# A change to a kernel

A Trainium2 kernel in raw Bass. Each change is traced through the code before it is run; then its result is given, and at the end why.

## The inputs

From the reference program:

~~~python
kernel_name = 'mk_adaln_d2_jaxref_r8_28c836'
~~~

The reference program's inputs, by name, type and shape:

~~~text
L0_attn_x: float32 [8, 256, 128]
L0_attn_w_qkv: float32 [384, 128]
L0_attn_w_gated: float32 [128, 128]
L0_attn_w_proj: float32 [128, 128]
L0_attn_gn_weight: float32 [128]
L0_attn_gn_bias: float32 [128]
L0_ffn_Wg: float32 [128, 8]
L0_ffn_W1: float32 [8, 128, 512]
L0_ffn_b1: float32 [8, 512]
L0_ffn_W2: float32 [8, 512, 128]
L0_ffn_b2: float32 [8, 128]
L0_c: float32 [8, 128]
L0_wmod: float32 [128, 768]
L1_attn_Wq: float32 [128, 128]
L1_attn_Wk: float32 [128, 128]
L1_attn_Wv: float32 [128, 128]
L1_attn_Wo: float32 [128, 128]
L1_ffn_router_w: float32 [8, 128]
L1_ffn_router_b: float32 [8]
L1_ffn_gate_w: float32 [8, 512, 128]
L1_ffn_up_w: float32 [8, 512, 128]
L1_ffn_down_w: float32 [8, 128, 512]
L1_c: float32 [8, 128]
L1_wmod: float32 [128, 768]
~~~

## The kernel

This version passes the check below. Parts that the changes do not touch are left out, as marked.

~~~python
from contextlib import ExitStack
import numpy as np
import concourse.bass as bass
from concourse import mybir
F32 = mybir.dt.float32
BF16 = mybir.dt.bfloat16
I32 = mybir.dt.int32
U32 = mybir.dt.uint32
ALU = mybir.AluOpType
ACT = mybir.ActivationFunctionType
AX_X = mybir.AxisListType.X
P = 128
NB, T, C = 8, 256, 128
H, HD = 16, 8
E, F = 8, 512
TOK = NB * T
NT = TOK // P
KT = T // P
FK = F // P
CHOICES = 2
TILES = (CHOICES * TOK + E * (P - 1)) // P
RING = 4
PEEL = TILES % RING + RING
TURNS = (TILES - PEEL) // RING - 1
# ... lines 25 to 29 left out
STACKS = 4
TWO_ONES = float(np.array([0x3F803F80], np.uint32).view(np.float32)[0])
CONST_COLS = [("ident", P), ("causal", P), ("same_head", P),
              ("head_avg", P), ("before", P), ("iota", P), ("expert_id", P), ("restart", P),
              ("steps128", 16), ("trash", TILES), ("tile_id", 32), ("pid1", 1)]
# ... lines 35 to 39 left out
D_MAJOR = np.arange(C).reshape(H, HD).T.reshape(-1)
def shape_constants():
# ... lines 42 to 59 left out
    put("ident", np.eye(P))
    put("causal", p[:, None] <= p[None, :])
    put("same_head", h[:, None] == h[None, :])
    put("head_avg", (h[:, None] == h[None, :]) / HD)
    put("before", p[:, None] < p[None, :])
    put("iota", p[None, :])
    put("expert_id", (p // NT)[None, :])
    put("restart", (p % NT != 0)[None, :])
    put("steps128", (P * np.arange(16))[None, :])
    put("trash", CHOICES * TOK + 1 + P * np.arange(TILES)[None, :] + p[:, None])
    put("tile_id", np.arange(2 * NT)[None, :])
    put("pid1", (p + 1)[:, None])
    return out.astype(np.float32), rotary.astype(np.float32)
LAYER0_TOTAL = {
    **dict.fromkeys(("x_t_ps", "h_t", "v_ps", "x_mid", "out_ps", "w_out", "o_t", "h_mul",
# ... lines 75 to 81 stand in the diff
    "pv_": 4 * NB, "slot_ps": CHOICES * NT, "hot_lane": CHOICES * NT, "hot_vals": 2, "gb_bc": 16,
    **{f"mod_bc{r}": 16 * NB // 4 for r in range(4)},
    "h_stored": 16 * NB // 2, "parts_out": 16 * NB // 2, "stacked": 96 * NB // 2, "pair_in": 32 * NB // 2,
    "y_out": 64 * NB // 2, "y_in": 16 * NB // 2,
}
def exists(n):
    return not isinstance(n, int) or 0 <= n < TILES
def all_tiles(eng, step):
    for n in range(PEEL):
        step(n, n % RING, n // RING)
    with eng.Fori(0, TURNS) as i:
        for u in range(PEEL, PEEL + RING):
            step(i * RING + u, u % RING, i + u // RING)
    for n in range(TILES - RING, TILES):
        step(n, n % RING, n // RING)
def split_layer(name):
    for at in (-1, -3):
        for base in (name[:at], name[:at - 1]):
            if base in LAYER0_TOTAL and name[at] in "01":
                return base, int(name[at]), name[at:][1:]
    return name, 0, ""
class Named(dict):
# ... lines 104 to 109 left out
def at_least(eng, sem, count, base=0):
    if not isinstance(count, int) or count > 0:
        eng.wait_ge(sem, count + base)
def cnt(b):
    return max(0, min(b + 1, NB))
def adaln_layers(nc, ins, out):
    ctx = ExitStack()
    with ctx:
        def sb(name, shape, dt=F32):
            return ctx.enter_context(nc.sbuf_tensor(name, [P] + shape, dt))
# ... lines 120 to 122 left out
        sem = Named(lambda name: handle["%s%s" % split_layer(name)[::2]])
        base = Named(lambda name: LAYER0_TOTAL[split_layer(name)[0]] * split_layer(name)[1]
                     if split_layer(name)[0] in LAYER0_TOTAL else 0)
        X = sb("X", [NT, C])
# ... lines 127 to 129 left out
        mod_pad = sb("mod_pad", [P])
        mod_t = mod_pad[:, 0:2 * 6 * NB].rearrange("p (l k b) -> p l k b", l=2, k=6)
        mod_rows = sb("mod_rows", [C])
        ones = sb("ones", [P])
        ones_b = sb("ones_b", [P], BF16)
        before_b = sb("before_b", [P], BF16)
        iota_b = sb("iota_b", [P], BF16)
        ident_b = sb("ident_b", [P], BF16)
        half_neg = sb("half_neg", [2])
        w_qk = sb("w_qk", [2 * C])
        w_v = sb("w_v", [C])
        w_proj = sb("w_proj", [C])
        gn = sb("gn", [2])
        router_w = sb("router_w", [2, E])
        router_b = sb("router_b", [E])
# ... lines 145 to 151 stand in the diff
        var_eps = sb("var_eps", [2, KT])
        rstd = sb("rstd", [2, KT])
        xh = sb("xh", [2, 2, KT, C])
        h_t = sb("h_t", [2, T])
        h_tok = sb("h_tok", [2, KT, C])
        h2_t = sb("h2_t", [T])
        rot = sb("rot", [2, 2 * T])
        qk = sb("qk", [3, 2 * T])
        rest = sb("rest", [2, 2 * T])
        parts = sb("parts", [2, PARTS, 2 * T], BF16)
        stack_q = sb("stack_q", [STACKS, H * T], BF16)
        stack_k = sb("stack_k", [STACKS, H * T], BF16)
        V = sb("V", [5, KT, H * 9 + 24])
        probs = sb("probs", [4, 512])
        y_pad = sb("y_pad", [2, 4 * T])
# ... lines 167 to 175 left out
        mod_bc = sb("mod_bc", [4, 3 * C])
        gb_bc = sb("gb_bc", [NB, C])
        w_out = sb("w_out", [2, C])
# ... lines 179 to 182 left out
        logits = sb("logits", [E, NT])
# ... lines 184 to 190 left out
        picked_b = sb("picked_b", [E, NT], BF16)
        tiles_before_b = sb("tiles_before_b", [E, NT], BF16)
        total_b = sb("total_b", [E], BF16)
        over = sb("over", [E, 16])
        n_tiles = sb("n_tiles", [E])
        tile_end = sb("tile_end", [E])
        tile_start = sb("tile_start", [E])
# ... lines 198 to 203 left out
        tile_exp_f = sb("tile_exp_f", [TILES])
        tile_exp = sb("tile_exp", [TILES], I32)
        ident_lo = sb("ident_lo", [TILES])
        ident_all = sb("ident_all", [TILES])
        empty = sb("empty", [TILES])
        empty_at = sb("empty_at", [TILES])
        wrap = sb("wrap", [TILES])
        src_f = sb("src_f", [TILES])
        src_row = sb("src_row", [TILES], U32)
        dst_row = sb("dst_row", [TILES], U32)
        h_tmp = sb("h_tmp", [KT, C])
        gate_tmp = sb("gate_tmp", [3, 2 * 2, NB])
        neg_mask = sb("neg_mask", [P], BF16)
        def guests(host, host_dt, layout):
            axes = "abcd"[:len(host.shape) - 1]
            flat = host[(slice(None),) * len(host.shape)]
            if len(axes) > 1:
                flat = flat.rearrange(f"p {' '.join(axes)} -> p ({' '.join(axes)})")
            if host_dt == BF16:
                flat = flat.bitcast(F32)
            views, at = [], 0
            for shape, dt in layout:
                words = int(np.prod(shape)) // (2 if dt == BF16 else 1)
                v = flat[:, at:at + words]
                at += words
                v = v.bitcast(dt) if dt != F32 else v
                if len(shape) > 1:
                    names = [f"n{i}" for i in range(len(shape))]
                    v = v.rearrange(f"p ({' '.join(names)}) -> p {' '.join(names)}", **dict(zip(names, shape)))
                views.append(v)
            return views
        (mod_w,) = guests(stack_q[:, STACKS - 1, :], BF16, [([2, 6 * C], F32)])
        sgate, y_state = guests(stack_q[:, STACKS - 1, :], BF16, [([6, T], F32), ([3, P], F32)])
        (w_now,) = guests(stack_q[:, STACKS - 1, :], BF16, [([2, 2, F], F32)])
        hid_t, hid_g = guests(stack_k[:, STACKS - 1, :], BF16, [([2, F], F32)] * 2)
        rotary, w_qks, w_gate, state, k_tok = guests(
# ... lines 240 to 245 stand in the diff
        x_rows, y_rows, x_t, r_eq, r_idx, second, picked, upto = guests(
            probs, F32, [([RING, C], F32), ([RING, C], F32), ([2, P], F32)] + [([E, NT], F32)] * 5)
        B2, pick, place, place_c = guests(y_pad, F32, [([E, C], F32), ([CHOICES, E, NT], F32)] + [([E, NT], F32)] * 2)
        bank = [ctx.enter_context(nc.psum_tensor(f"bank{i}", [P, 512], F32)) for i in range(4)]
        pair = [ctx.enter_context(nc.psum_tensor(f"pair{i}", [P, 1024], F32)) for i in range(2)]
        P0, P1, P2, Y0 = bank
        HIDDEN = P1[:, :], P2[:, :]
        UP = Y0[:, :], pair[0][:, 0:512]
        Y_ROWS = pair[0][:, 512:512 + C], pair[1][:, 0:C]
        parts_d = dram("parts_d", [2, 2, PARTS, 2, HD, H * T], BF16)
        y_d = dram("y_d", [2, 2, HD + 1, H, T])
        den_d = dram("den_d", [2, H, T])
        max_d = dram("max_d", [2, 2 * H, T], BF16)
        mod_d = dram("mod_d", [P, C])
        h_d = [dram(f"h_d{l}", [TOK, C]) for l in range(2)]
        ye_d = [dram(f"ye_d{l}", [CHOICES * TOK + TILES * P, C]) for l in range(2)]
# ... lines 262 to 272 left out
        LAG = {0: dict(scores=2, back=4, route=5, last=6), 1: dict(scores=2, max_rows=3, probs=4, dens=5, back=6, route=7, last=7)}
# ... lines 274 to 279 left out
        def _(sp):
# ... lines 281 to 295 left out
            sp.dma_start(router_b[:, :], ins["router_b"].rearrange("(a e) -> a e", a=1).broadcast_to((P, E)))\
              .then_inc(sem["late_in"], 16)
            def store_h(l, b):
                sp.wait_ge(sem[f"h_tok{l}"], base[f"h_tok{l}"] + 2 * (b + 1))
                sp.dma_start(h_d[l][b * T:(b + 1) * T, :].rearrange("(k p) c -> p k c", p=P), h_tok[:, b % 2])\
                  .then_inc(sem[f"h_stored{l}_{b % 2}"], 16)
            def store_parts(l, b):
                sp.wait_ge(sem[f"part3_{l}"], base[f"part3_{l}"] + b + 1)
                d = parts_d[l, b % 2]
                at_least(sp, sem[f"stacked{l}_{b % 2}"], 96 * (b // 2), base[f"stacked{l}_{b % 2}"])
                sp.dma_start(d.rearrange("a s d (h t) -> (d h) (a s) t", t=T),
                             parts[:, b % 2, :, :].rearrange("p a (s t) -> p (a s) t", s=2))\
                  .then_inc(sem[f"parts_out{l}_{b % 2}"], 16)
            def load_stacks(l, b):
                d = parts_d[l, b % 2]
                sp.wait_ge(sem[f"parts_out{l}_{b % 2}"], base[f"parts_out{l}_{b % 2}"] + 16 * (b // 2 + 1))
                if l == 0 and b < STACKS - 1:
                    sp.wait_ge(sem[f"stack_q_set"], b + 1)
                    sp.wait_ge(sem[f"stack_k_set"], b + 1)
                if l == 1 and b == STACKS - 1:
                    sp.wait_ge(sem["stack_q_set"], STACKS)
                    sp.wait_ge(sem["stack_k_set"], STACKS)
# ... lines 318 to 323 left out
                for k_part, n in ((0, 3), (1, 2), (2, 1)):
                    sp.dma_start(stack_q[row:row + n * HD, r, :], d[0:n, 0]).then_inc(sem[f"stacked{l}_{b % 2}"], 16)
                    k_src = d[k_part:k_part + 1, 1]
                    sp.dma_start(stack_k[row:row + n * HD, r, :], k_src.broadcast_to((n, HD, H * T)) if n > 1 else k_src)\
                      .then_inc(sem[f"stacked{l}_{b % 2}"], 16)
                    row += n * HD
            def unpad_y(l, b):
# ... lines 331 to 336 left out
                for j in range(4):
                    dst = y_d[l, b % 2, 0:rows].rearrange("d (g j) t -> j d g t", j=4)[j]
                    src = y_pad[32 * j:32 * j + rows, b % 2, :]
                    sp.dma_start(dst, src.rearrange("d (g t) -> d g t", g=4)).then_inc(sem[f"y_out{l}_{b % 2}"], 16)
            def load_y(l, b):
                sp.wait_ge(sem[f"y_out{l}_{b % 2}"], base[f"y_out{l}_{b % 2}"] + 64 * (b // 2 + 1))
                at_least(sp, sem[f"o_t{l}"], cnt(b - 3), base[f"o_t{l}"])
                sp.dma_start(y_t[:, b % 3, :], y_d[l, b % 2, 0:HD].rearrange("d h t -> (d h) t"))\
                  .then_inc(sem[f"y_in{l}_{b % 2}"], 16)
# ... lines 346 to 365 left out
            def load_pair(l, b):
                if b == 0:
                    for r in range(RING):
                        sp.wait_ge(sem[f"scattered{r}_{l}"],
                                   base[f"scattered{r}_{l}"] + LAYER0_TOTAL[f"scattered{r}"])
                at_least(sp, sem[f"mixed{l}"], 2 * cnt(b - 2), base[f"mixed{l}"])
                src = ye_d[l][0:CHOICES * TOK, :].rearrange("(a b k p) c -> b p a k c", a=CHOICES, k=KT, p=P)[b]
                for a in range(CHOICES):
                    sp.dma_start(y_pair[:, b % 2, a], src[:, a]).then_inc(sem[f"pair_in{l}_{b % 2}"], 16)
# ... lines 375 to 377 left out
            def load_mod(l, b):
# ... lines 379 to 383 left out
                sp.dma_start(mod_bc[:, b % 4, :].rearrange("p (k c) -> p k c", k=3),
                             mod_of(l, slice(2, 5), b).broadcast_to((P, 3, C))).then_inc(sem[f"mod_bc{b % 4}_{l}"], 16)
            def load_gb(l):
                if l == 1:
                    sp.wait_ge(sem["mix3_0"], NB)
                sp.dma_start(gb_bc[:, :, :], mod_of(l, 5, slice(0, NB)).broadcast_to((P, NB, C))).then_inc(sem[f"gb_bc{l}"], 16)
# ... lines 390 to 446 left out
        def _(pe):
            def transpose_x(l, b):
# ... lines 449 to 451 left out
                for k in range(KT):
                    i = pe.transpose(P0[:, k * P:(k + 1) * P], xh[:, 0, b % 2, k], const("ident"))
                i.then_inc(sem[f"x_t_ps{l}"], 1)
            def project_qk(l, b):
# ... lines 456 to 458 left out
                for side in range(2):
                    i = pe.matmul(P0[:, side * T:(side + 1) * T], w_qk[:, side * C:(side + 1) * C], h_t[:, b % 2],
                                  start=True, stop=True)
                i.then_inc(sem[f"qk_ps{l}"], 1)
            def project_qks(b):
                at_least(pe, sem["gn_avg"], cnt(b - 4))
                for side in range(2):
                    i = pe.matmul(P1[:, side * T:(side + 1) * T], w_qks[:, side * C:(side + 1) * C], h_t[:, b % 2],
# ... lines 467 to 475 left out
            def retention_scores(b, g):
# ... lines 477 to 480 left out
                for n in range(8):
                    at = (8 * (g % 2) + n) * T + ch * P
                    i = pe.matmul(pair[g % 2][:, n * P:(n + 1) * P], stack_k[:, r, at:at + P], stack_q[:, r, at:at + P],
# ... lines 484 to 498 left out
            def keys_to_tokens(b):
# ... lines 500 to 502 left out
                pe.transpose(P1[:, 0:P], qk[:, b % 3, T:T + P], const("ident")).then_inc(sem["k_tok_ps"], 1)
            def key_value_state(b):
                pe.wait_ge(sem["k_tok"], b + 1)
                at_least(pe, sem["rot_a"], cnt(b + 2))
                v = V[:, b % 5, 0, 0:C].rearrange("p (h d) -> p d h", d=HD)
                pe.matmul(P0[:, 0:C], k_tok[:, :], v, start=True, stop=True).then_inc(sem["state_ps"], 1)
            def state_to_y(b):
                pe.wait_ge(sem["state"], b + 1)
                at_least(pe, sem["gated0"], cnt(b + 2))
                pe.matmul(P2[:, 0:P], state[:, :], qk[:, b % 3, P:T], start=True, stop=True).then_inc(sem["y_state_ps"], 1)
# ... lines 513 to 523 left out
            def transpose_h2(l, b):
                pe.wait_ge(sem[f"h_tok{l}"], base[f"h_tok{l}"] + 2 * (b + 1))
                for k in range(KT):
                    i = pe.transpose(P0[:, k * P:(k + 1) * P], h_tok[:, b % 2, k], const("ident"))
                i.then_inc(sem[f"h2_ps{l}"], 1)
            def route_logits(l, b):
# ... lines 530 to 532 left out
                for k in range(KT):
                    i = pe.matmul(P1[:, k * E:(k + 1) * E], h2_t[:, k * P:(k + 1) * P], router_w[:, l, :],
# ... lines 535 to 538 left out
            for l in range(2):
                for k in range(6):
                    i = pe.matmul(P2[:, (6 * l + k) * NB:(6 * l + k + 1) * NB], mod_w[:, l, k * C:(k + 1) * C],
# ... lines 542 to 597 left out
            def routing(l):
# ... lines 599 to 601 left out
                    pe.wait_ge(sem["bf16_consts"], 4)
                flat = lambda t: t[:, :, :].rearrange("p e i -> p (e i)")
                pe.matmul(P0[:, 0:P], before_b[:, :], flat(picked_b), start=True, stop=False)
                pe.matmul(P0[:, 0:P], ones_b[:, :], flat(tiles_before_b), start=False, stop=True)\
                  .then_inc(sem[f"ranks_ps{l}"], 1)
                pe.wait_ge(sem[f"total_b{l}"], base[f"total_b{l}"] + 1)
                pe.matmul(P1[:, 0:E], ones_b[:, :], total_b[:, :], start=True, stop=True).then_inc(sem[f"counts_ps{l}"], 1)
                pe.wait_ge(sem[f"hot_vals{l}"], base[f"hot_vals{l}"] + 2)
                for n in range(CHOICES * NT):
                    pe.wait_ge(sem[f"hot_lane{l}"], base[f"hot_lane{l}"] + n + 1)
                    pe.matmul(P2[:, 0:2 * TILES], hot_lane[:, n % 4, :], hot_vals[:, n].rearrange("p a j -> p (a j)"),
                              start=(n == 0), stop=(n == CHOICES * NT - 1)).then_inc(sem[f"slot_ps{l}"], 1)
            def expert_tiles(l):
                def transpose_rows(n, r, uses):
                    pe.wait_ge(sem[f"gathered{r}_{l}"], base[f"gathered{r}_{l}"] + 16 * (uses + 1))
# ... lines 617 to 623 stand in the diff
                            i = pe.matmul(banks[r % 2][:, k * P:(k + 1) * P], w_now[:, r % 2, which, k * P:(k + 1) * P],
# ... lines 625 to 635 stand in the diff
                    first(n, r)
                    if exists(n + 1):
# ... lines 638 to 645 stand in the diff
            routing(0)
            expert_tiles(0)
            half = [[pair[i][:, k * 512:(k + 1) * 512] for k in range(2)] for i in range(2)]
            def max_scores(b, g):
                ps = half[0][g % 2]
                if g == 0:
                    pe.wait_ge(sem[f"stacked1_{b % 2}"], base[f"stacked1_{b % 2}"] + 96 * (b // 2 + 1))
                at_least(pe, sem["maxed"], 12 * b + g - 1)
                r = b % STACKS
                if g < 4:
                    cells = [(4 * g + n, 0, P) for n in range(4)]
                else:
                    cells = [(2 * (g - 4) + n, P, T) for n in range(2)]
                for n, (h, t0, keys) in enumerate(cells):
                    i = pe.matmul(ps[:, n * keys:(n + 1) * keys], stack_q[0:MAX_ROW, r, h * T + t0:h * T + t0 + P],
# ... lines 661 to 663 left out
                for n, at in enumerate(diag_blocks):
                    i = pe.matmul(ps[:, at:at + P], ident_b[:, :], neg_mask[:, :], start=False, stop=(n == len(cells) - 1),
# ... lines 666 to 747 left out
        def _(ve):
            def norm_stats(l, which, b):
                tag = f"{l}_{which}"
                for k in range(KT):
                    ve.bn_stats(stats[:, which, k], X[:, b * KT + k, :]).then_inc(sem[f"stats{tag}"], 1)
                ve.wait_ge(sem[f"stats{tag}"], base[f"stats{tag}"] + 2 * (b + 1))
                for k in range(KT):
                    ve.bn_aggr(mv[:, which, k], stats[:, which, k]).then_inc(sem[f"mv{tag}"], 1)
                ve.wait_ge(sem[f"mv{tag}"], base[f"mv{tag}"] + 2 * (b + 1))
                ve.tensor_scalar(var_eps[:, which, :], mv[:, which, :, 1], EPS, None, ALU.add).then_inc(sem[f"var{tag}"], 1)
            def norm_apply(l, which, b):
                tag = f"{l}_{which}"
                ve.wait_ge(sem[f"rstd{tag}"], base[f"rstd{tag}"] + b + 1)
                if which == 0:
# ... lines 762 to 764 left out
                for k in range(KT):
                    ve.tensor_scalar(xh[:, which, b % 2, k], X[:, b * KT + k, :], mv[:, which, k, 0:1], rstd[:, which, k:k + 1],
                                     ALU.subtract, ALU.mult).then_inc(sem[f"xh{tag}"], 1)
            def read_logits(l, b):
                ve.wait_ge(sem[f"logits_ps{l}"], base[f"logits_ps{l}"] + b + 1)
                dst = logits[:, :, b * KT:(b + 1) * KT].rearrange("p e k -> p k e")
                src = P1[:, 0:KT * E].rearrange("p (k e) -> p k e", e=E)
                if l == 0:
                    ve.tensor_copy(dst, src).then_inc(sem[f"logits{l}"], 1)
                else:
                    ve.tensor_tensor(dst, src, router_b[:, :].unsqueeze(1).broadcast_to((P, KT, E)), ALU.add)\
                      .then_inc(sem[f"logits{l}"], 1)
            def add_to_x(l, b):
                ve.wait_ge(sem[f"out_ps{l}"], base[f"out_ps{l}"] + b + 1)
                xs = X[:, b * KT:(b + 1) * KT, :]
                ve.tensor_tensor(xs, P1[:, 0:T].rearrange("p (k c) -> p k c", k=KT), xs, ALU.add)\
# ... lines 781 to 789 left out
            def group_stats(b):
# ... lines 791 to 793 left out
                ve.tensor_tensor(y[:, P:T], y[:, P:T], y_state[:, b % 3, :], ALU.add).then_inc(sem["y_sum"], 1)
# ... lines 795 to 800 left out
                ve.scalar_tensor_tensor(out=gn_mv[:, 1:2], in0=gn_mv[:, 0:1], scalar=gn_mv[:, 0:1], in1=gn_mv[:, 1:2],
                                        op0=ALU.mult, op1=ALU.add).then_inc(sem["gn_sq"], 1)
            def group_var(b):
# ... lines 804 to 807 left out
                ve.tensor_scalar(gn_ve[:, 1:2], gn_ve[:, 0:1], -1.0, EPS, ALU.mult, ALU.add).then_inc(sem["gn_var"], 1)
# ... lines 809 to 820 left out
            def rotate(b):
# ... lines 822 to 825 left out
                ve.tensor_tensor(rot[:, 0], P0[:, :], rotary[:, 0], ALU.mult).then_inc(sem["rot_a"], 1)
                ve.wait_ge(sem["qks_ps"], b + 1)
                ve.tensor_tensor(rot[:, 1], P1[:, :], rotary[:, 1], ALU.mult).then_inc(sem["rot_b"], 1)
            def mask_state(b):
                ve.wait_ge(sem["state_ps"], b + 1)
                at_least(ve, sem["y_state_ps"], b)
                ve.tensor_tensor(state[:, :], P0[:, 0:C], const("same_head"), ALU.mult).then_inc(sem["state"], 1)
# ... lines 833 to 845 left out
            ve.tensor_scalar(ready[:, :, :, 1], raw[:, :, :, 1], 1.0, None, ALU.add).then_inc(sem["mod_t"], 1)
# ... lines 847 to 855 left out
            ve.tensor_tensor(ready[:, :, :, 2], pos, low, ALU.add).then_inc(sem["mod_t"], 1)
# ... lines 857 to 894 left out
            def routing(l):
# ... lines 896 to 901 left out
                over_e = lambda t: t.unsqueeze(1).broadcast_to((P, E, NT))
# ... lines 903 to 906 left out
                ids = const("expert_id").rearrange("p (e i) -> p e i", e=E)
                for choice, (src, top) in enumerate(((L, r_max), (second[:, :, :], r_max2))):
                    if choice == 1:
                        done(ve.scalar_tensor_tensor(out=second[:, :, :], in0=pick[:, 0], scalar=-BIG, in1=L,
                                                     op0=ALU.mult, op1=ALU.add))
                    done(ve.tensor_reduce(top[:, :], by_tile(src), AX_X, ALU.max))
                    done(ve.tensor_tensor(r_eq[:, :, :], src, over_e(top[:, :]), ALU.is_equal))
                    done(ve.scalar_tensor_tensor(out=r_idx[:, :, :], in0=r_eq[:, :, :], scalar=-64.0, in1=ids,
                                                 op0=ALU.mult, op1=ALU.add))
# ... lines 916 to 918 left out
                done(ve.tensor_tensor(picked[:, :, :], pick[:, 0], pick[:, 1], ALU.add))
                ve.tensor_copy(picked_b[:, :, :], picked[:, :, :]).then_inc(sem[f"picked_b{l}"], 1)
                flat = lambda t: t[:, :, :].rearrange("p e i -> p (e i)")
                done(ve.tensor_tensor_scan(flat(upto), const("restart"), flat(picked), 0.0, ALU.mult, ALU.add))
# ... lines 923 to 926 left out
                done(ve.tensor_tensor(over[:, :, :], P1[:, 0:E].unsqueeze(2).broadcast_to((P, E, 16)),
                                      const("steps128").unsqueeze(1).broadcast_to((P, E, 16)), ALU.is_gt))
                done(ve.tensor_reduce(n_tiles[:, :], over[:, :, :], AX_X, ALU.add))
                done(ve.tensor_tensor_scan(tile_end[:, :], ones[:, 0:E], n_tiles[:, :], 0.0, ALU.mult, ALU.add))
                done(ve.tensor_tensor(tile_start[:, :], tile_end[:, :], n_tiles[:, :], ALU.subtract))
                ve.wait_ge(sem[f"ranks_ps{l}"], base[f"ranks_ps{l}"] + 1)
                done(ve.scalar_tensor_tensor(out=place[:, :, :], in0=tile_start[:, :].unsqueeze(2).broadcast_to((P, E, NT)),
                                             scalar=float(P), in1=P0[:, 0:P].rearrange("p (e i) -> p e i", e=E),
                                             op0=ALU.mult, op1=ALU.add))
                for choice in range(CHOICES):
                    done(ve.tensor_tensor(place_c[:, :, :], pick[:, choice], place[:, :, :], ALU.mult))
                    done(ve.tensor_reduce(slot[:, choice * NT:(choice + 1) * NT], by_tile(place_c[:, :, :]), AX_X, ALU.add))
# ... lines 939 to 943 left out
                done(ve.tensor_tensor(hot_tile[:, :, :], slot_tile[:, :].unsqueeze(2).broadcast_to((P, CHOICES * NT, TILES)),
                                      const("iota")[:, 0:TILES].unsqueeze(1).broadcast_to((P, CHOICES * NT, TILES)),
# ... lines 946 to 948 left out
                ve.tensor_tensor(hot_vals[:, :, 1, :], hot_tile[:, :, :],
                                 const("tile_id").unsqueeze(2).broadcast_to((P, CHOICES * NT, TILES)), ALU.mult)\
# ... lines 951 to 955 left out
                done(ve.tensor_tensor(ended[:, :, :], tile_end[:, :].unsqueeze(1).broadcast_to((P, TILES, E)),
                                      const("iota")[:, 0:TILES].unsqueeze(2).broadcast_to((P, TILES, E)), ALU.is_le))
                done(ve.tensor_reduce(tile_exp_f[:, :], ended[:, :, :], AX_X, ALU.add))
                ve.tensor_scalar(tile_exp[:, :], tile_exp_f[:, :], float(E - 1), None, ALU.min).then_inc(sem[f"tile_exp{l}"], 1)
                ve.wait_ge(sem[f"slot_ps{l}"], base[f"slot_ps{l}"] + CHOICES * NT)
                done(ve.tensor_copy(ident_lo[:, :], P2[:, 0:TILES]))
                done(ve.scalar_tensor_tensor(out=ident_all[:, :], in0=P2[:, TILES:2 * TILES], scalar=float(P), in1=ident_lo[:, :],
                                             op0=ALU.mult, op1=ALU.add))
                done(ve.tensor_scalar(wrap[:, :], ident_all[:, :], TOK + 0.5, -float(TOK), ALU.is_gt, ALU.mult))
                done(ve.scalar_tensor_tensor(out=src_f[:, :], in0=wrap[:, :], scalar=-1.0, in1=ident_all[:, :],
                                             op0=ALU.add, op1=ALU.add))
                ve.tensor_scalar(src_row[:, :], src_f[:, :], 0.0, None, ALU.max).then_inc(sem[f"src_row{l}"], 1)
                done(ve.tensor_scalar(empty[:, :], ident_all[:, :], 0.5, None, ALU.is_lt))
                done(ve.tensor_tensor(empty_at[:, :], empty[:, :], const("trash"), ALU.mult))
                ve.scalar_tensor_tensor(out=dst_row[:, :], in0=empty_at[:, :], scalar=-1.0, in1=ident_all[:, :],
                                        op0=ALU.add, op1=ALU.add).then_inc(sem[f"dst_row{l}"], 1)
                ve.wait_ge(sem[f"gap_exp{l}"], base[f"gap_exp{l}"] + 1)
                done(ve.tensor_scalar(gap_den[:, :], gap_exp[:, :], 1.0, None, ALU.add))
# ... lines 974 to 1024 stand in the diff
                for k in range(KT):
                    ve.wait_ge(sem[f"mix1_{l}"], base[f"mix1_{l}"] + 2 * b + k + 1)
                    at_least(ve, sem[f"mix3_{l}"], b, base[f"mix3_{l}"])
                    ve.scalar_tensor_tensor(out=y_mix2[:, k, :], in0=y_pair[:, b % 2, 1, k],
                                            scalar=weight[:, 1, b * KT + k:b * KT + k + 1], in1=y_mix[:, k, :],
                                            op0=ALU.mult, op1=ALU.add).then_inc(sem[f"mixed{l}"], 1)
            def mix_into_x(l, b):
                ve.wait_ge(sem[f"mix3_{l}"], base[f"mix3_{l}"] + b + 1)
                xs = X[:, b * KT:(b + 1) * KT, :]
                ve.tensor_tensor(xs, xs, y_mix3[:, :, :], ALU.add).then_inc(sem[f"mixed_x{l}"], 1)
            routing(0)
            expert_tiles(0)
            def max_of(b, g):
                ve.wait_ge(sem["scores_max"], 12 * b + g + 1)
                if g == 0:
# ... lines 1040 to 1055 left out
            def rest_of_qk(b):
                ve.wait_ge(sem["part1_1"], base["part1_1"] + b + 1)
                at_least(ve, sem["part3_1"], cnt(b - 2), base["part3_1"])
                ve.tensor_tensor(rest[:, b % 2, :], P0[:, :], parts[:, b % 2, 0, :], ALU.subtract).then_inc(sem["rest1_1"], 1)
# ... lines 1060 to 1106 left out
        def _(act):
            def modulate(l, b):
# ... lines 1109 to 1112 left out
                act.activation(h_t[:, b % 2], P0[:, 0:T], ACT.Identity, bias=mod_t[:, l, 0, b:b + 1],
                               scale=mod_t[:, l, 1, b:b + 1]).then_inc(sem[f"h_t{l}"], 1)
            def keep_y(b, ch):
                act.copy(y_pad[:, b % 2, :].rearrange("p (g c t) -> p c g t", g=4, c=KT)[:, ch],
                         Y0[:, :].rearrange("p (g t) -> p g t", g=4)).then_inc(sem["y_pad0"], 1)
            def first_part(l, b):
                at_least(act, sem[f"parts_out{l}_{b % 2}"], 16 * (b // 2), base[f"parts_out{l}_{b % 2}"])
                if l == 0:
                    act.wait_ge(sem["qk0"], b + 1)
                    act.copy(parts[:, b % 2, 0, :], qk[:, b % 3, :]).then_inc(sem["part1_0"], 1)
                else:
                    act.wait_ge(sem["qk_ps1"], base["qk_ps1"] + b + 1)
                    act.copy(parts[:, b % 2, 0, :], P0[:, :]).then_inc(sem["part1_1"], 1)
            def second_part(l, b):
                act.wait_ge(sem[f"rest1_{l}"], base[f"rest1_{l}"] + b + 1)
                act.copy(parts[:, b % 2, 1, :], rest[:, b % 2, :]).then_inc(sem[f"part2_{l}"], 1)
            def keep_h2(l, b):
                act.wait_ge(sem[f"h2_ps{l}"], base[f"h2_ps{l}"] + b + 1)
                at_least(act, sem[f"logits_ps{l}"], b, base[f"logits_ps{l}"])
                act.copy(h2_t[:, :], P0[:, 0:T]).then_inc(sem[f"h2_t{l}"], 1)
# ... lines 1133 to 1135 left out
            act.activation(sc_t[:, :, :], c_t[:, :, :], ACT.Silu).then_inc(sem["silu_c"], 1)
            act.wait_ge(sem["mod_rows_ps"], 1)
            act.copy(mod_rows[:, :], P1[:, 0:P]).then_inc(sem["mod_rows"], 1)
            act.dma_start(W1[:, :, :], ins["w1"].rearrange("e c f -> c e f")).then_inc(sem["experts0_in"], 16)
            act.dma_start(W2[:, :, :, :], ins["w2"].rearrange("e (k p) c -> p e k c", p=P)).then_inc(sem["experts0_in"], 16)
            act.dma_start(B1[:, :, :], ins["b1"]).then_inc(sem["experts0_in"], 16)
            act.dma_start(W_up[:, :, :], ins["up_w"].rearrange("e c f -> c e f")).then_inc(sem["up_in"], 16)
            for s in STEPS[0]:
# ... lines 1144 to 1147 left out
                if m is not None:
                    act.wait_ge(sem["k_tok_ps"], m + 1)
                    at_least(act, sem["state_ps"], m)
                    act.copy(k_tok[:, :], P1[:, 0:P]).then_inc(sem["k_tok"], 1)
                if z is not None:
                    act.wait_ge(sem["gn_avg_ps"], z + 1)
                    at_least(act, sem["gn_b"], z)
                    act.copy(gn_avg[:, :], P1[:, 0:2]).then_inc(sem["gn_avg"], 1)
                if a is not None:
# ... lines 1157 to 1161 left out
                    act.copy(V[:, a % 5, :, 0:C], P2[:, 0:T].rearrange("p (k c) -> p k c", k=KT)).then_inc(sem["v_0"], 1)
                    at_least(act, sem["o_t0"], cnt(a - 6))
                    act.activation(sgate[:, a % 6, :], P2[:, T:2 * T], ACT.Silu).then_inc(sem["gated0"], 1)
                if m is not None:
                    act.wait_ge(sem["pv_0"], 4 * m + 2)
                    at_least(act, sem[f"y_out0_{m % 2}"], 64 * (m // 2))
                    keep_y(m, 0)
                    act.wait_ge(sem["y_state_ps"], m + 1)
                    at_least(act, sem["y_sum"], cnt(m - 3))
                    act.copy(y_state[:, m % 3, :], P2[:, 0:P]).then_inc(sem["y_state"], 1)
                if a is not None:
                    second_part(0, a)
                if m is not None:
                    act.wait_ge(sem["pv_0"], 4 * m + 4)
                    keep_y(m, 1)
                if y is not None:
                    keep_h2(0, y)
# ... lines 1179 to 1197 stand in the diff
                act.activation(gap_exp[:, :], gap[:, :], ACT.Exp).then_inc(sem[f"gap_exp{l}"], 1)
            def mix1(l, b):
                act.wait_ge(sem[f"pair_in{l}_{b % 2}"], base[f"pair_in{l}_{b % 2}"] + 32 * (b // 2 + 1))
                act.wait_ge(sem[f"weights{l}"], base[f"weights{l}"] + 1)
                for k in range(KT):
                    at_least(act, sem[f"mixed{l}"], 2 * (b - 1) + k + 1, base[f"mixed{l}"])
                    act.activation(y_mix[:, k, :], y_pair[:, b % 2, 0, k], ACT.Copy, scale=weight[:, 0, b * KT + k:b * KT + k + 1])\
                       .then_inc(sem[f"mix1_{l}"], 1)
            for r in range(2):
                act.wait_ge(sem[f"y_out0_{r}"], 64 * (NB // 2))
            b2 = ins["b2"].rearrange("(a e) c -> a (e c)", a=1)
            act.dma_start(B2[:, :, :].rearrange("p e c -> p (e c)"), b2.broadcast_to((P, E * C))).then_inc(sem["experts0_in"], 16)
# ... lines 1210 to 1216 stand in the diff
                b = stages(1, s)
                a, w, y, mx = b["front"], b["probs"], b["route"], b["max_rows"]
                def keep_v():
                    act.wait_ge(sem["v_ps1"], base["v_ps1"] + a + 1)
                    if a == 0:
                        act.wait_ge(sem["v_ones"], 1)
                    at_least(act, sem["pv_1"], 12 * cnt(a - 5), base["pv_1"])
                    act.copy(V[:, a % 5, :, 0:9 * H].rearrange("p k (h e) -> p k h e", e=9)[:, :, :, 0:HD],
                             P1[:, 0:T].rearrange("p (k h d) -> p k h d", k=KT, d=HD)).then_inc(sem["v_1"], 1)
                if s == -1:
                    mix1(0, 0)
                    mix1(0, 1)
                for g in range(12):
                    if w is not None:
                        act.wait_ge(sem["scores_exp"], 12 * w + g + 1)
# ... lines 1232 to 1236 left out
                    if g == 1 and mx is not None:
                        act.wait_ge(sem["max_t_ps"], mx + 1)
                        at_least(act, sem[f"max_out{mx % 2}"], 16 * (mx // 2))
                        act.copy(max_t[0:2 * H, mx % 2, :], P1[0:2 * H, 0:P].bitcast(BF16)).then_inc(sem["max_t"], 1)
# ... lines 1241 to 1248 left out
                    if g == 8 and w is not None:
                        act.wait_ge(sem["pv_1"], base["pv_1"] + 12 * w + 6)
                        at_least(act, sem[f"y_out1_{w % 2}"], 64 * (w // 2), base[f"y_out1_{w % 2}"])
                        act.copy(y_pad[:, w % 2, 0:512], Y0[:, :]).then_inc(sem["y_pad1"], 1)
                    if g == 9 and y is not None:
                        keep_h2(1, y)
                if w is not None:
                    act.wait_ge(sem["pv_1"], base["pv_1"] + 12 * w + 12)
                    act.copy(y_pad[:, w % 2, 512:1024], P2[:, :]).then_inc(sem["y_pad1"], 1)
# ... lines 1258 to 1262 left out
        def _(gp):
            def inverse_root(l, which, b):
                gp.wait_ge(sem[f"var{l}_{which}"], base[f"var{l}_{which}"] + b + 1)
                gp.tensor_tensor(rstd[:, which, :], var_eps[:, which, :], half_neg[:, :], ALU.pow)\
                  .then_inc(sem[f"rstd{l}_{which}"], 1)
            def modulate_rows(l, b):
                gp.wait_ge(sem[f"xh{l}_1"], base[f"xh{l}_1"] + 2 * (b + 1))
                gp.wait_ge(sem[f"mod_bc{b % 4}_{l}"], base[f"mod_bc{b % 4}_{l}"] + 16 * (b // 4 + 1))
                wide = lambda k: mod_bc[:, b % 4, k * C:(k + 1) * C].unsqueeze(1).broadcast_to((P, KT, C))
                at_least(gp, sem[f"h_stored{l}_{b % 2}"], 16 * (b // 2), base[f"h_stored{l}_{b % 2}"])
# ... lines 1273 to 1275 left out
                gp.tensor_tensor(h_tok[:, b % 2], h_tmp[:, :, :], wide(1), ALU.add).then_inc(sem[f"h_tok{l}"], 2)
            def scale_w_out(l, b):
# ... lines 1278 to 1281 left out
                gp.wait_ge(sem[f"mod_bc{b % 4}_{l}"], base[f"mod_bc{b % 4}_{l}"] + 16 * (b // 4 + 1))
                at_least(gp, sem[f"out_ps{l}"], cnt(b - 2), base[f"out_ps{l}"])
                gp.tensor_tensor(w_out[:, b % 2, :], w_proj[:, :], mod_bc[:, b % 4, 0:C], ALU.mult).then_inc(sem[f"w_out{l}"], 1)
            def rest0(b):
                gp.wait_ge(sem["part1_0"], b + 1)
                gp.tensor_tensor(rest[:, b % 2, :], qk[:, b % 3, :], parts[:, b % 2, 0, :], ALU.subtract).then_inc(sem["rest1_0"], 1)
# ... lines 1288 to 1293 left out
            gp.memset(stack_k[:, 0, :].bitcast(F32), TWO_ONES).then_inc(sem["stack_k_set"], 1)
# ... lines 1295 to 1303 left out
                gp.memset(stack_k[:, r, :].bitcast(F32), TWO_ONES).then_inc(sem["stack_k_set"], 1)
                gp.memset(stack_q[:, r, :].bitcast(F32), 0.0).then_inc(sem["stack_q_set"], 1)
            for s in STEPS[0]:
# ... lines 1307 to 1312 left out
                if a is not None:
# ... lines 1314 to 1316 left out
                    gp.tensor_tensor(qk[:, a % 3, :], rot[:, 0], rot[:, 1], ALU.add).then_inc(sem["qk0"], 1)
# ... lines 1318 to 1335 left out
            def expert_tiles(l):
                def gather(n):
                    at_least(gp, sem[f"x_t_e_ps{l}"], n - RING + 1, base[f"x_t_e_ps{l}"])
                    gp.indirect_dma_start(out=x_rows[:, n % RING, :], out_offset=None, in_=h_d[l],
                                          in_offset=bass.IndirectOffsetOnAxis(ap=src_row[:, n:n + 1], axis=0))\
                      .then_inc(sem[f"gathered{n % RING}_{l}"], 16)
                def scatter(n):
                    gp.wait_ge(sem[f"y_rows{l}"], base[f"y_rows{l}"] + n + 1)
                    gp.indirect_dma_start(out=ye_d[l], out_offset=bass.IndirectOffsetOnAxis(ap=dst_row[:, n:n + 1], axis=0),
                                          in_=y_rows[:, n % RING, :], in_offset=None)\
                      .then_inc(sem[f"scattered{n % RING}_{l}"], 16)
                gp.wait_ge(sem[f"src_row{l}"], base[f"src_row{l}"] + 1)
                for r in range(2):
                    gp.wait_ge(sem[f"h_stored{l}_{r}"], base[f"h_stored{l}_{r}"] + 16 * (NB // 2))
                for n in range(RING):
                    gather(n)
                gp.wait_ge(sem[f"dst_row{l}"], base[f"dst_row{l}"] + 1)
                for n in range(TILES):
                    if n >= 1 and n + RING - 1 < TILES:
                        gather(n + RING - 1)
                    scatter(n)
            def mix3(l, b):
# ... lines 1358 to 1361 left out
                gp.tensor_tensor(y_mix3[:, :, :], y_mix2[:, :, :], gb_bc[:, b, :].unsqueeze(1).broadcast_to((P, KT, C)),
# ... lines 1363 to 1365 left out
            for s in STEPS[1]:
# ... lines 1367 to 1374 left out
                for g in range(12):
                    if w is not None:
                        gp.wait_ge(sem["exped"], 12 * w + g + 1)
                        _, s0, t0, cols = exp_cells(g)[0]
# ... lines 1379 to 1403 left out
def kernel(**inputs):
# ... lines 1405 to 1407 left out
    pair_swap = np.arange(C) ^ 1
    w_qkv = a["L0_attn_w_qkv"]
    q_w, k_w, v_w = w_qkv[0:C], w_qkv[C:2 * C], w_qkv[2 * C:]
    order, swapped = D_MAJOR, pair_swap[D_MAJOR]
    consts, rotary = shape_constants()
    arrays = {
# ... lines 1414 to 1424 left out
        "w1": a["L0_ffn_W1"], "b1": a["L0_ffn_b1"].reshape(E, FK, P).transpose(2, 0, 1), "w2": a["L0_ffn_W2"], "b2": a["L0_ffn_b2"],
# ... lines 1426 to 1437 left out
    out = nc.dram_tensor("out_x", (NB, T, C), F32, kind="ExternalOutput").ap()
# ... lines 1439 to 1441 left out
~~~

## The check

Each version is built for the chip and then run in the instruction-level simulator with its race detector on. The run must end, and the outputs must be finite and agree with the reference within bounds. A version can fail by a data race, a semaphore race, a deadlock, NaN or inf, wrong values, a read of memory that it has not written, or a refusal by the build. The simulator fills memory that was never written with NaN and refuses most reads of bytes that still belong to an earlier tile. The race detector takes semaphore waits and drains, with what follows from them, as order. Queue order serves between TensorE's matmuls and transposes, except in the row-tile case below; on another engine it does not order a compute instruction's write after an earlier compute instruction's read, whatever the distance. It also counts as data races, when nothing orders them, two engines on one PSUM bank and 32-partition quadrant, reads included; two matmuls from different row tiles of one tiling mode into one bank and quadrant; and two Pool instructions in which different Q7 cores both read or both write the same 16 partitions, the cores being counted from each operand's start partition. A wait on an engine's compute instruction covers its earlier compute instructions. Most reads of SBUF or PSUM bytes last written under another tensor's name are refused, padding included.

## Change 1, to the kernel above

~~~diff
--- before.py
+++ after.py
@@ -75,7 +75,8 @@
                      "h2_ps", "h2_t", "logits_ps", "logits", "qk_ps", "part1_", "rest1_", "part2_", "part3_", "var", "rstd",
                      "mix3_", "mixed_x", "v_"), NB),
     **dict.fromkeys(("stats", "mv", "xh", "h_tok", "y_pad", "mix1_", "mixed"), 2 * NB),
-    **dict.fromkeys(("x_t", "x_t_e_ps", "hidden_ps", "w_now", "hid_t", "y_ps", "y_rows"), TILES),
+    **dict.fromkeys(("x_t", "x_t_e_ps", "hidden_ps", "act_hid", "hid_t", "y_ps", "y_rows"), TILES),
+    "w_now": 2 * TILES, "w2_now": 2 * TILES,
     **{f"{way}{r}": 16 * ((TILES - r + RING - 1) // RING) for way in ("gathered", "scattered") for r in range(RING)},
     **dict.fromkeys(("ranks_ps", "counts_ps", "total_b", "picked_b", "tiles_before_b", "src_row", "dst_row", "tile_exp",
                      "gap", "gap_exp", "weights"), 1),
@@ -145,7 +146,7 @@
         W1 = sb("W1", [E, F])
         W_up = sb("W_up", [E, F])
         B1 = sb("B1", [E, FK])
-        b_now = sb("b_now", [2, FK])
+        b_now = sb("b_now", [RING, FK])
         W2 = sb("W2", [E, FK, C])
         stats = sb("stats", [2, KT, 6])
         mv = sb("mv", [2, KT, 2])
@@ -240,6 +241,7 @@
             stack_k[:, STACKS - 1, :], BF16, [([2, 2 * T], F32), ([2 * C], F32), ([C], F32), ([C], F32), ([C], F32)])
         y_mix, y_mix2, y_mix3, den_bc, max_t = guests(
             qk, F32, [([KT, C], F32)] * 3 + [([2, T], F32), ([2, T], BF16)])
+        w2_now, b2_now = guests(qk, F32, [([2, FK, C], F32), ([2, C], F32)])
         (y_pair,) = guests(rot, F32, [([2, CHOICES, KT, C], F32)])
         hot_vals, hot_lane = guests(parts, BF16, [([CHOICES * NT, 2, TILES], BF16), ([4, P], BF16)])
         hot_tile, ended = guests(rest, F32, [([CHOICES * NT, TILES], BF16), ([TILES, E], F32)])
@@ -617,7 +619,9 @@
                     pe.transpose(P0[:, 0:P], x_rows[:, r, :], const("ident")).then_inc(sem[f"x_t_e_ps{l}"], 1)
                 def first(n, r):
                     pe.wait_ge(sem[f"x_t{l}"], base[f"x_t{l}"] + n + 1)
-                    pe.wait_ge(sem[f"w_now{l}"], base[f"w_now{l}"] + n + 1)
+                    pe.wait_ge(sem[f"w_now{l}"], base[f"w_now{l}"] + 2 * n + 2)
+                    if l == 0:
+                        at_least(pe, sem["act_hid0"], n - 1)
                     at_least(pe, sem[f"hid_t{l}"], n - 1, base[f"hid_t{l}"])
                     for which, (banks, done) in enumerate(((HIDDEN, f"hidden_ps{l}"), (UP, "up_ps"))[:l + 1]):
                         for k in range(FK):
@@ -625,11 +629,13 @@
                                           x_t[:, r % 2, :], start=True, stop=True)
                         i.then_inc(sem[done], 1)
                 def second(n, r):
-                    expert = pe.value_load(tile_exp[0:1, bass.ds(n, 1)], min_val=0, max_val=E - 1)
                     at_least(pe, sem[f"y_rows{l}"], n - 1, base[f"y_rows{l}"])
+                    pe.wait_ge(sem[f"w2_now{l}"], base[f"w2_now{l}"] + (n + 1) * (2 - l))
+                    if l == 0:
+                        pe.wait_ge(sem["act_hid0"], n + 1)
                     pe.wait_ge(sem[f"hid_t{l}"], base[f"hid_t{l}"] + n + 1)
                     for k in range(FK):
-                        i = pe.matmul(Y_ROWS[r % 2], hid_t[:, r % 2, k * P:(k + 1) * P], W2[:, bass.ds(expert, 1), k, :],
+                        i = pe.matmul(Y_ROWS[r % 2], hid_t[:, r % 2, k * P:(k + 1) * P], w2_now[:, r % 2, k, :],
                                       start=(k == 0), stop=(k == FK - 1))
                     i.then_inc(sem[f"y_ps{l}"], 1)
                 def step(n, r, uses):
@@ -638,8 +644,6 @@
                         transpose_rows(n + 1, (r + 1) % RING, uses + (r + 1) // RING)
                     if exists(n - 1):
                         second(n - 1, (r - 1) % RING)
-                pe.wait_ge(sem[f"tile_exp{l}"], base[f"tile_exp{l}"] + 1)
-                pe.wait_ge(sem[f"experts{l}_in"], 64 if l == 0 else 32)
                 transpose_rows(0, 0, 0)
                 all_tiles(pe, step)
                 second(TILES - 1, (TILES - 1) % RING)
@@ -974,51 +978,43 @@
                 done(ve.reciprocal(weight[:, 0, :], gap_den[:, :]))
                 ve.tensor_tensor(weight[:, 1, :], gap_exp[:, :], weight[:, 0, :], ALU.mult).then_inc(sem[f"weights{l}"], 1)
             def expert_tiles(l):
-                def expert_of(n):
-                    return ve.value_load(tile_exp[0:1, bass.ds(n, 1)], min_val=0, max_val=E - 1)
-                def copy_weights(n, r):
-                    e = expert_of(n)
+                def copy_second(n, r):
+                    e = ve.value_load(tile_exp[0:1, bass.ds(n, 1)], min_val=0, max_val=E - 1)
+                    ve.tensor_copy(w2_now[:, r % 2], W2[:, bass.ds(e, 1), :, :].rearrange("p e k c -> p (e k) c"))\
+                      .then_inc(sem[f"w2_now{l}"], 1)
                     if l == 0:
-                        ve.tensor_copy(b_now[:, r % 2, :], B1[:, bass.ds(e, 1), :]).then_inc(sem["b_now"], 1)
-                        ve.tensor_copy(w_now[:, r % 2, 0, :], W1[:, bass.ds(e, 1), :]).then_inc(sem["w_now0"], 1)
-                    else:
-                        ve.tensor_copy(w_now[:, r % 2, 0, :], W1[:, bass.ds(e, 1), :]).then_inc(sem["gate_now"], 1)
-                        ve.tensor_copy(w_now[:, r % 2, 1, :], W_up[:, bass.ds(e, 1), :]).then_inc(sem["w_now1"], 1)
+                        ve.tensor_copy(b2_now[:, r % 2, :], B2[:, bass.ds(e, 1), :]).then_inc(sem["w2_now0"], 1)
                 def keep_rows(n, r, uses):
                     if l == 0:
-                        e = expert_of(n)
+                        ve.wait_ge(sem["w2_now0"], 2 * n + 2)
+                    at_least(ve, sem[f"scattered{r}_{l}"], 16 * uses, base[f"scattered{r}_{l}"])
                     ve.wait_ge(sem[f"y_ps{l}"], base[f"y_ps{l}"] + n + 1)
-                    at_least(ve, sem[f"scattered{r}_{l}"], 16 * uses, base[f"scattered{r}_{l}"])
                     if l == 0:
-                        ve.tensor_tensor(y_rows[:, r, :], Y_ROWS[r % 2], B2[:, bass.ds(e, 1), :], ALU.add)\
-                          .then_inc(sem["y_rows0"], 1)
+                        ve.tensor_tensor(y_rows[:, r, :], Y_ROWS[r % 2], b2_now[:, r % 2, :], ALU.add).then_inc(sem["y_rows0"], 1)
                     else:
                         ve.tensor_copy(y_rows[:, r, :], Y_ROWS[r % 2]).then_inc(sem["y_rows1"], 1)
                 def step(n, r, uses):
                     at_least(ve, sem[f"y_ps{l}"], n - 1, base[f"y_ps{l}"])
                     if l == 0:
+                        ve.wait_ge(sem["w_now0"], 2 * n + 2)
                         ve.wait_ge(sem["hidden_ps0"], n + 1)
-                        ve.wait_ge(sem["b_now"], n + 1)
-                        for k in range(FK):
+                        for k in range(FK // 2):
                             i = ve.tensor_scalar(hid_t[:, r % 2, k * P:(k + 1) * P], HIDDEN[r % 2][:, k * P:(k + 1) * P],
-                                                 b_now[:, r % 2, k:k + 1], 0.0, ALU.add, ALU.max)
+                                                 b_now[:, r, k:k + 1], 0.0, ALU.add, ALU.max)
                         i.then_inc(sem["hid_t0"], 1)
                     else:
+                        ve.wait_ge(sem["act_hid1"], base["act_hid1"] + n + 1)
                         ve.wait_ge(sem["up_ps"], n + 1)
-                        ve.wait_ge(sem["hid_g"], n + 1)
                         ve.tensor_tensor(hid_t[:, r % 2, :], UP[r % 2], hid_g[:, r % 2, :], ALU.mult).then_inc(sem["hid_t1"], 1)
                     if exists(n - 1):
                         keep_rows(n - 1, (r - 1) % RING, uses - (r == 0))
                     if l == 0:
-                        ve.wait_ge(sem["hid_t0"], n + 1)
-                    if exists(n + 2):
-                        copy_weights(n + 2, r)
+                        at_least(ve, sem["y_rows0"], n)
+                    if exists(n + 1):
+                        copy_second(n + 1, r + 1)
                 ve.wait_ge(sem[f"tile_exp{l}"], base[f"tile_exp{l}"] + 1)
                 ve.wait_ge(sem[f"experts{l}_in"], 64 if l == 0 else 32)
-                if l == 1:
-                    ve.wait_ge(sem["up_in"], 16)
-                copy_weights(0, 0)
-                copy_weights(1, 1)
+                copy_second(0, 0)
                 all_tiles(ve, step)
                 keep_rows(TILES - 1, (TILES - 1) % RING, (TILES - 1) // RING)
             def mix(l, b):
@@ -1179,19 +1175,45 @@
             def expert_tiles(l):
                 def keep_x_t(n, r):
                     act.wait_ge(sem[f"x_t_e_ps{l}"], base[f"x_t_e_ps{l}"] + n + 1)
+                    act.copy(x_t[:, r % 2, :], P0[:, 0:P]).then_inc(sem[f"x_t{l}"], 1)
+                def copy_first(n, r, e):
                     if l == 0:
-                        at_least(act, sem["hidden_ps0"], n - 1)
+                        act.copy(b_now[:, r, :], B1[:, bass.ds(e, 1), :].rearrange("p e k -> p (e k)")).then_inc(sem["w_now0"], 1)
+                        act.copy(w_now[:, r % 2, 0, :], W1[:, bass.ds(e, 1), :].rearrange("p e f -> p (e f)"))\
+                           .then_inc(sem["w_now0"], 1)
                     else:
-                        at_least(act, sem["up_ps"], n - 1)
-                    act.copy(x_t[:, r % 2, :], P0[:, 0:P]).then_inc(sem[f"x_t{l}"], 1)
+                        act.copy(w_now[:, r % 2, 0, :], W1[:, bass.ds(e, 1), :].rearrange("p e f -> p (e f)"))\
+                           .then_inc(sem["w_now1"], 1)
+                        act.copy(w_now[:, r % 2, 1, :], W_up[:, bass.ds(e, 1), :].rearrange("p e f -> p (e f)"))\
+                           .then_inc(sem["w_now1"], 1)
+                def expert_of(n):
+                    return act.value_load(tile_exp[0:1, bass.ds(n, 1)], min_val=0, max_val=E - 1)
                 def step(n, r, uses):
+                    e = expert_of(n + 2) if exists(n + 2) else None
+                    if l == 0:
+                        act.wait_ge(sem["w_now0"], 2 * n + 2)
+                        act.wait_ge(sem["hidden_ps0"], n + 1)
+                        at_least(act, sem["y_ps0"], n - 1)
+                        for k in range(FK // 2, FK):
+                            i = act.activation(hid_t[:, r % 2, k * P:(k + 1) * P], HIDDEN[r % 2][:, k * P:(k + 1) * P],
+                                               ACT.Relu, bias=b_now[:, r, k:k + 1])
+                        i.then_inc(sem["act_hid0"], 1)
+                    else:
+                        at_least(act, sem["hid_t1"], n - 1, base["hid_t1"])
+                        act.wait_ge(sem["hidden_ps1"], base["hidden_ps1"] + n + 1)
+                        act.activation(hid_g[:, r % 2, :], HIDDEN[r % 2], ACT.Silu).then_inc(sem["act_hid1"], 1)
                     if exists(n + 1):
                         keep_x_t(n + 1, r + 1)
-                    if l == 1:
-                        act.wait_ge(sem["hidden_ps1"], base["hidden_ps1"] + n + 1)
-                        at_least(act, sem["hid_t1"], n - 1, base["hid_t1"])
-                        act.activation(hid_g[:, r % 2, :], HIDDEN[r % 2], ACT.Silu).then_inc(sem["hid_g"], 1)
-                keep_x_t(0, 0)
+                    if exists(n + 2):
+                        copy_first(n + 2, (r + 2) % RING, e)
+                act.wait_ge(sem[f"tile_exp{l}"], base[f"tile_exp{l}"] + 1)
+                act.wait_ge(sem[f"experts{l}_in"], 64 if l == 0 else 32)
+                if l == 1:
+                    act.wait_ge(sem["up_in"], 16)
+                for n in range(2):
+                    copy_first(n, n, expert_of(n))
+                    if n == 0:
+                        keep_x_t(0, 0)
                 all_tiles(act, step)
             def gap_exp_of(l):
                 act.wait_ge(sem[f"gap{l}"], base[f"gap{l}"] + 1)
@@ -1210,7 +1232,8 @@
             gap_exp_of(0)
             expert_tiles(0)
             act.wait_ge(sem["y_ps0"], TILES)
-            act.wait_ge(sem["w_now0"], TILES)
+            act.wait_ge(sem["w_now0"], 2 * TILES)
+            act.wait_ge(sem["w2_now0"], 2 * TILES)
             act.dma_start(W1[:, :, :], ins["gate_w"].rearrange("e c f -> c e f")).then_inc(sem["experts1_in"], 16)
             act.dma_start(W2[:, :, :, :], ins["down_w"].rearrange("e (k p) c -> p e k c", p=P)).then_inc(sem["experts1_in"], 16)
             for s in STEPS[1]:
~~~

### Trace

1. The hunks, in order.
 - Totals: `act_hid` is new at TILES; `w_now` and the new `w2_now` become 2*TILES.
 - `b_now` grows from 2 to RING=4 slots (8 more words per partition).
 - `w2_now` [2,4,128] and `b2_now` [2,128] become guests of `qk`.
 - PE `first`: waits `w_now` at 2n+2, and `act_hid0` at n-1 in layer 0.
 - PE `second`: the register load goes, `w2_now[:, r % 2, k, :]` replaces W2, and waits on `w2_now` and `act_hid0` are added. Two opening PE waits go.
 - VE: `copy_weights` goes and `copy_second` comes. In layer 0 `step` handles only k=0,1 of `hid_t`. `keep_rows` reads `b2_now`.
 - ACT: `copy_first` fills `b_now` and `w_now`. In layer 0 `step` handles k=2,3 of `hid_t` with Relu.
 - The ACT waits before reloading W1 and W2 change.

2. Constants. TILES = 5112//128 = 39, PEEL = 3+4 = 7, TURNS = 32//4-1 = 7. The peel covers n=0..6, the loop 7..34, the tail 35..38. The indices `r + 1` are only used modulo 2, and `copy_first` gets `(r + 2) % RING`, so `b_now` slots stay within 0..3.

3. Semaphore bases. `split_layer("w2_now1")` gives `w2_now`, layer 1, base 78. Layer 0 increments it twice a tile (W2 and B2), 78 in all; PE waits `(n + 1) * (2 - l)`, which is 2(n+1) in layer 0 and n+1 over the base in layer 1. `w_now0` also gets two a tile, 78, and layer 1 two. `act_hid0` gets 39. All agree with the table, and each semaphore has increments from one engine only.

4. Does `qk` hold the guests? `qk` has 3*512 = 1536 words; the new ones take 1024+256 = 1280. They overlap `y_mix`, `y_mix2`, `y_mix3` and `den_bc`, but not `max_t`, which starts at 1280. `mix1(0, 0)` writes `y_mix` on ACT after `act.wait_ge(sem["y_ps0"], TILES)`, so PE's reads of layer 0 are done. In layer 1 `load_pair` waits for every scatter, which follows `y_rows1` and so `y_ps1`. These overlaps close.

5. First trips in layer 0. ACT waits for `tile_exp0` and 64 on `experts0_in`, does `copy_first(0)` (w_now0=2), `keep_x_t(0, 0)`, then `copy_first(1)` (w_now0=4). PE has issued `transpose_rows(0)`, then `first(0)` needs x_t=1 and w_now=2. It writes HIDDEN[0] = P1, all 512 columns, and raises `hidden_ps0` to 1. VE has done `copy_second(0, 0)`. No cycle appears at tile 0.

6. Who reads P1 next? VE, in step 0: `ve.wait_ge(sem["w_now0"], 2 * n + 2)`, `ve.wait_ge(sem["hidden_ps0"], n + 1)`, then two `tensor_scalar` reads of `HIDDEN[r % 2][:, k * P:(k + 1) * P]` for k=0,1, columns 0..255 of P1. ACT, in step 0: the same two waits, then two `act.activation` reads for k=2,3, columns 256..511 of P1. P1 is one [P,512] float32 tensor, 2 KiB per partition, one bank, and both engines use all 128 partitions, so all four quadrants.

7. Is there an order between the two? VE's wait on `w_now0` of 2 is met by `copy_first(0)`, which precedes ACT's step 0 and says nothing of its activations. ACT waits on neither `hid_t0` nor `y_rows0` there; its `at_least(act, sem["y_ps0"], n - 1)` is skipped at n=0. VE nowhere waits on `act_hid0`. Both streams are released by the one increment `hidden_ps0`=1.
 The Trainium skill's PSUM page states that ScalarE and VectorE on one bank and quadrant collide even when both only read and the columns are disjoint. The check counts this pair as a data race.

8. A middle trip, n=10: r=2, HIDDEN[0] = P1. Both wait for `w_now0` 22, `hidden_ps0` 11 and `y_ps0` 9. `y_ps0`=9 orders tile 8's halves, through PE's waits on `hid_t` and `act_hid0`, but not tile 10's. At n=38 it is the same. Odd tiles do it on P2. The conflict repeats on all 39 tiles.

9. Do PE's overwrites hold? `first(n)` waits `act_hid0` and `hid_t0` at n-1, so both readers of tile n-2 are done before the same bank is written. `hid_t` slot reuse: VE and ACT both wait `y_ps0` at n-1, so second(n-2) has read it. Both close.

10. `b_now`: `copy_first(n + 2)` rewrites the slot of tile n-2. VE's reads there precede `hid_t0`=n-1, which PE took before `y_ps0`=n-1, which ACT awaits. Closes.

11. `w_now` in layer 1: ACT awaits `hidden_ps1` n+1 but not `up_ps`. Could it overwrite the up weights of tile n? Before `copy_first(n + 2)`, `keep_x_t(n + 1, r + 1)` waits `x_t_e_ps1` at n+2. PE issues that transpose after both products of `first(n)`; a wait on it covers the earlier matmuls, since PE completes matmuls in program order. Closes, as does `x_t`.

12. `w2_now` and `b2_now`: `copy_second(n + 1)` reuses the slot of tile n-1. `keep_rows(n - 1)` has waited `y_ps` at n, and in layer 0 `y_rows0` at n covers the VE read of `b2_now`. Closes. B2's last read is covered by `w2_now0` at 78 before ACT goes on to reloads.

13. Legality. ACT's bias is the [P,1] float32 `b_now[:, r, k:k + 1]`, PSUM is read by VE and ACT only, and the copies go SBUF to SBUF. Relu is in every table set. Nothing in these lines calls for a refusal. Layer 1 keeps gate (P1/P2) on ACT and up (Y0/pair[0]) on VE, so it has no shared-bank read.

14. Weighing. The counts, slot reuse and guests close. What stays open is the unordered pair in step 7, from layer 0's tile 0: VE and ACT on P1, all quadrants, released by one semaphore. It rests on no unlucky schedule, since no printed wait orders the two. Forecast: a data race, a PSUM bank conflict between the two halves of the layer-0 hidden activation.

Verdict before the run: it fails with a data race (chance of passing: 4 in 100).

### Result

The version failed with a data race.

~~~text
PsumBankConflict: PSUM bank conflict (core 0): Activation READ(bank1) and the earlier DVE READ(bank1) both use PSUM bank 1, partitions 0-31, and nothing orders them: the earlier instruction is DVE instruction #353 and engine Activation is only synchronized with DVE instructions through #343.
Prior Instruction I-4750 : DVE TensorScalarPtr out=[dt.float32@stack_k_set+6272:[[8192, 128], [1, 128]]] in=[dt.float32@bank1_set+128:[[512, 128], [1, 128]], dt.float32@b_now_set+1:[[16, 128], [1, 1]], 0] op0=AluOpType.add reverse0=False op1=AluOpType.max reverse1=False apply_transpose=False is_tensor_scalar_addr=False is_scalar_tensor_tensor=False is_tensor_tensor_scan=False negate_second_output=False  update:S[hid_t]++1
Current Instruction I-6750 : ACT Activation wait:S[hidden_ps]>=1 out=[dt.float32@stack_k_set+6400:[[8192, 128], [1, 128]]] in=[dt.float32@bank1_set+256:[[512, 128], [1, 128]], dt.float32@b_now_set+2:[[16, 128], [1, 1]], 1, 0] func=ActivationFunctionType.Relu 
~~~

## Trying a fix

Step 7 of the trace found this. DVE #353, `TensorScalarPtr` at `bank1_set+128`, is the k=1 half of tile 0. The ACT instruction reads `bank1_set+256`, its k=2 block, behind `hidden_ps` 1. ACT is ordered with DVE only through #343. The same slip falls on P2.

~~~diff
--- before.py
+++ after.py
@@ -626,5 +626,6 @@
                     for which, (banks, done) in enumerate(((HIDDEN, f"hidden_ps{l}"), (UP, "up_ps"))[:l + 1]):
                         for k in range(FK):
-                            i = pe.matmul(banks[r % 2][:, k * P:(k + 1) * P], w_now[:, r % 2, which, k * P:(k + 1) * P],
+                            target = UP if l == 0 and k >= FK // 2 else banks
+                            i = pe.matmul(target[r % 2][:, k * P:(k + 1) * P], w_now[:, r % 2, which, k * P:(k + 1) * P],
                                           x_t[:, r % 2, :], start=True, stop=True)
                         i.then_inc(sem[done], 1)
@@ -1196,5 +1197,5 @@
                         at_least(act, sem["y_ps0"], n - 1)
                         for k in range(FK // 2, FK):
-                            i = act.activation(hid_t[:, r % 2, k * P:(k + 1) * P], HIDDEN[r % 2][:, k * P:(k + 1) * P],
+                            i = act.activation(hid_t[:, r % 2, k * P:(k + 1) * P], UP[r % 2][:, k * P:(k + 1) * P],
                                                ACT.Relu, bias=b_now[:, r, k:k + 1])
                         i.then_inc(sem["act_hid0"], 1)
~~~

In layer 0 VE keeps P1 and P2, while ACT reads k=2,3 from Y0 and the first half of pair[0], banks that only layer 1 used here. PE's `act_hid0` wait at n-1 guards their reuse, and `second` of the last tile waits for 39. `Y_ROWS` lies in other banks. No count changes. The remaining risk is an earlier or later user of Y0 or pair[0] in left-out lines, or a second fault. Chance of passing: 86 in 100.

The patched version passed the check.

The run confirms that with k=2,3 in Y0 and the first bank of pair[0] the check finds no fault; it does not show what a chip does, since the patched version was not run on one. The patch cures the fault by giving each engine its own banks. It adds no wait, keeps the split between VE and ACT, and gives up only two banks that layer 0's expert tiles had left idle. Both hunks were tested together.

## Why change 1 failed

The rule that decides is the one on the Trainium skill's PSUM page: two engines on one bank and quadrant conflict, reads and disjoint columns included, unless something orders them. Before the change VE alone read all four blocks of HIDDEN in layer 0, so no such pair existed there. On a chip, not run here, that page measures wrong read data and error 1004 when such reads overlap, so harm is likely.

The trace in hindsight. Step 7 decided it: no printed wait orders ACT's tile-0 reads of P1 with VE's. Recounted: 39 tiles, a peel of 7, 7 turns, totals of 78, guests of 1280 words in `qk`, and waits of 22, 11 and 9 at n=10. Step 4 tested only later users of `qk`; it left untested that layer 0's attention reads of `qk` end before the first `copy_second`, which rests partly on left-out lines. The patched version keeps those guests and passed, so the simulator accepts them, as it does the slot reuse in steps 9 to 12. No second fault showed.

To carry over. When a change splits one PSUM tile's evacuation between VectorE and ScalarE, check that the halves lie in different banks or quadrants, or that a wait orders the reads; disjoint columns do not suffice.
